# A change to a kernel

A Trainium2 kernel in raw Bass. Each change is traced through the code before it is run; then its result is given, and at the end why.

## The inputs

The reference program's inputs, by name, type and shape:

~~~text
L0_attn_hidden_states: float32 [2, 1024, 128]
L0_attn_ln_w: float32 [128]
L0_attn_ln_b: float32 [128]
L0_attn_in_proj_w: float32 [128, 512]
L0_attn_in_proj_b: float32 [512]
L0_attn_conv_w: float32 [256, 4]
L0_attn_conv_b: float32 [256]
L0_attn_x_proj_w: float32 [256, 96]
L0_attn_dt_proj_w: float32 [64, 256]
L0_attn_dt_proj_b: float32 [256]
L0_attn_A_log: float32 [256, 16]
L0_attn_D: float32 [256]
L0_attn_out_proj_w: float32 [256, 128]
L0_attn_out_proj_b: float32 [128]
L0_ffn_w1_w: float32 [512, 128]
L0_ffn_w1_s: float32 [512]
L0_ffn_w2_w: float32 [512, 128]
L0_ffn_w2_s: float32 [512]
L0_ffn_h1_w: float32 [512, 512]
L0_ffn_h1_s: float32 [512]
L0_ffn_h2_w: float32 [512, 512]
L0_ffn_h2_s: float32 [512]
L0_ffn_w3_w: float32 [128, 512]
L0_ffn_w3_s: float32 [128]
L1_attn_w_qkv: float32 [3072, 128]
L1_attn_w_out: float32 [128, 1024]
L1_attn_b_out: float32 [128]
L1_ffn_input_ids: int32 [2, 64]
L1_ffn_gate_w: float32 [16, 128]
L1_ffn_gate_b: float32 [16]
L1_ffn_w13: float32 [16, 128, 128]
L1_ffn_w2: float32 [16, 128, 64]
L1_ffn_w13_s: float32 [128, 128]
L1_ffn_w2_s: float32 [128, 64]
~~~

## The kernel

This version passes the check below. Parts that the changes do not touch are left out, as marked.

~~~python
from contextlib import ExitStack
import concourse.bass as bass
from concourse import mybir
F32 = mybir.dt.float32
F32R = mybir.dt.float32r
BF16 = mybir.dt.bfloat16
U32 = mybir.dt.uint32
ALU = mybir.AluOpType
ACT = mybir.ActivationFunctionType
AX = mybir.AxisListType
P = 128
BATCH = 2
SEQ = 1024
TOK = BATCH * SEQ
CH = 512
NCH = TOK // CH
# ... lines 17 to 33 left out
HD = 64
# ... lines 35 to 37 left out
BLK = SEQ // P
NH = BATCH * HEADS
LAST = NH - 1
ATTN_SUMS = NH // 2 + 1
SLOTS = 5
COLS = [slice(ch * CH, (ch + 1) * CH) for ch in range(NCH)]
HALF = [slice(h * CH, (h + 1) * CH) for h in range(2)]
# ... lines 45 to 52 left out
ACT_EVENTS = (
    "norm_squared", "norm_logs",
# ... lines 55 to 57 left out
    "moe_w_hi", "moe_xn_hi", "moe_scores", "moe_silu", "moe_comb_hi", "moe_hi",
    "at_wv_hi", "at_xn_hi", "at_qk_hi", "at_v_hi", "at_sum", "at_dev", "at_exp", "at_pv_out",
)
DVE_EVENTS = (
    "consts", "norm_centred", "norm_done", "norm_scaled",
# ... lines 63 to 69 stand in the diff
POOL_EVENTS = (
    "ffn_in_parts", "ffn_lo", "mb_zeros", "mb_soft", "mb_dtx", "mb_silu", "mb_gated", "mb_hc", "moe_pair_rows", "moe_w_lo", "moe_xn_lo", "moe_lo",
    "at_wv_lo", "at_v_ones", "at_spare", "at_w_hi", "at_w_lo", "at_lo", "at_norm",
# ... lines 73 to 83 left out
        self.eng, self.met = engine, {}
    def wait_ge(self, sem, value):
        if value > self.met.get(sem.name, 0):
            self.eng.wait_ge(sem, value)
            self.met[sem.name] = value
def load_logs(act):
# ... lines 90 to 95 stand in the diff
    pe.eng.matmul(out, w_lo, x_hi, start=False, stop=False)
    return pe.eng.matmul(out, w_hi, x_lo, start=False, stop=last)
def norm_mean(pe, c, ps, src):
    pe.eng.matmul(ps, c.mean_mat[:], src, start=True, stop=True).then_inc(c.sem["norm_mean"])
def norm_centre(dve, c, n, ps, src, dst):
    dve.wait_ge(c.sem["norm_mean"], n + 1)
    dve.eng.tensor_tensor(dst, src, ps, ALU.subtract).then_inc(c.sem["norm_centred"])
def norm_square(act, c, n, dst, inv):
    act.wait_ge(c.sem["norm_centred"], n + 1)
    act.eng.activation(inv, dst, ACT.Square).then_inc(c.sem["norm_squared"])
def norm_variance(pe, c, n, ps, inv):
    pe.wait_ge(c.sem["norm_squared"], n + 1)
    pe.eng.matmul(ps, c.mean_mat[:], inv, start=True, stop=True).then_inc(c.sem["norm_var"])
def norm_inverse(act, c, n, ps, inv, sq):
    logs = c.sem["norm_logs"]
    act.wait_ge(c.sem["norm_var"], n + 1)
    act.eng.activation(inv, ps, ACT.Ln, bias=c.eps[:, 0:1]).then_inc(logs)
    act.wait_ge(logs, 3 * n + 1)
    act.eng.activation(inv, inv, ACT.Exp, scale=-0.5).then_inc(logs)
    act.wait_ge(logs, 3 * n + 2)
    act.eng.activation(sq, inv, ACT.Square).then_inc(logs)
def norm_finish(dve, c, n, ps, dst, inv, sq):
    done = c.sem["norm_done"]
    dve.wait_ge(c.sem["norm_logs"], 3 * n + 3)
    dve.eng.scalar_tensor_tensor(sq, ps, c.eps[:, 0:1], sq, ALU.add, ALU.mult).then_inc(done)
    dve.wait_ge(done, 3 * n + 1)
    dve.eng.scalar_tensor_tensor(sq, sq, 3.0, inv, ALU.subtract, ALU.mult).then_inc(done)
    dve.wait_ge(done, 3 * n + 2)
    dve.eng.scalar_tensor_tensor(dst, dst, -0.5, sq, ALU.mult, ALU.mult).then_inc(done)
# ... lines 125 to 134 left out
def ffn_bank(first, step, m, j):
    at = {"gate": 2 * (j * KH + m), "up": 2 * (j * KH + m) + 1, "h1": 16 + j * KH + m, "h2": 24 + j * KH + m, "out": 32 + j}
    return (first // 2 * FFN_TAKES + at[step]) % 6
def ffn_bank_free(pe, c, t, first, step, m, j):
    at = {"gate": 2 * (j * KH + m), "up": 2 * (j * KH + m) + 1, "h1": 16 + j * KH + m, "h2": 24 + j * KH + m, "out": 32 + j}
    place = first // 2 * FFN_TAKES + at[step] - 6
    if place < 0:
        return
    pair, at = divmod(place, FFN_TAKES)
# ... lines 144 to 150 left out
def ffn_pe(c, m_, t):
    pe, sem, w = c.pe, c.sem, c.ffn_parts
    n0 = 4 * t
    for j in range(2):
        if t == 0:
            pe.wait_ge(sem[f"x_load{j}"], 16)
# ... lines 157 to 162 stand in the diff
            for m in range(KH):
                cut = slice(m * P, (m + 1) * P)
                u = ffn_u(t, first, m, j)
                x = (m_.xn_hi[:, COLS[ch]], m_.xn_lo[:, COLS[ch]])
# ... lines 167 to 169 left out
                products(pe, m_.ps[ffn_bank(first, "gate", m, j)], True, True,
# ... lines 171 to 173 left out
                products(pe, m_.ps[ffn_bank(first, "up", m, j)], True, True,
                         [part[:, cut] for part in w["w2"]], x).then_inc(sem["ffn_up"])
        for layer, name in enumerate(("h1", "h2")):
# ... lines 177 to 180 left out
            for j in range(2):
                for m in range(KH):
                    hi, lo = m_.parts[layer][j]
                    ps = m_.ps[ffn_bank(first, name, m, j)]
# ... lines 185 to 191 left out
                    if layer == 0 and first + 2 < NCH and slot == 0:
                        for i in range(2):
                            if t == 0:
                                pe.wait_ge(sem[f"x_load{first + 2 + i}"], 16)
                            pe.wait_ge(sem["norm_done"], 3 * (n0 + first + i) + 1)
# ... lines 197 to 211 left out
def ffn_act(c, m_, t):
    act, sem = c.act, c.sem
    n0 = 4 * t
# ... lines 215 to 219 left out
    if t == 0:
        act.wait_ge(sem["ffn_h1_load"], 16)
        act.eng.activation(c.ffn_parts["h1"][0][:], m_.raw["h1"][:], ACT.Copy).then_inc(sem["ffn_w_hi"])
        act.wait_ge(sem["ffn_load"], c.ffn_load_count)
    for first in range(0, NCH, 2):
# ... lines 225 to 232 left out
        for layer, (name, s) in enumerate((("h1", c.sh1), ("h2", c.sh2))):
            for j in range(2):
                for m in range(KH):
# ... lines 236 to 248 left out
                    if t == 0 and first == 0 and layer == 0 and slot in FFN_LATE_HI:
                        k = FFN_LATE_HI[slot]
                        act.eng.activation(c.ffn_parts[k][0][:], m_.raw[k][:], ACT.Copy).then_inc(sem["ffn_w_hi"])
    act.wait_ge(sem["x_ffn"], (t + 1) * NCH)
def ffn_dve(c, m_, t):
    dve, sem = c.dve, c.sem
    n0 = 4 * t
    def split_xn(i, ch):
        dve.wait_ge(sem["norm_done"], 3 * (n0 + ch) + 3)
        dve.eng.tensor_copy(m_.xn_hi[:, COLS[ch]], m_.xn[i]).then_inc(sem["ffn_xn_hi"])
        dve.wait_ge(sem["ffn_xn_hi"], t * NCH + ch + 1)
        dve.eng.tensor_tensor(m_.xn_lo[:, COLS[ch]], m_.xn[i], m_.xn_hi[:, COLS[ch]].bitcast(F32),
                              ALU.subtract).then_inc(sem["ffn_xn_lo"])
    def split_hidden(v, j, layer, m):
        hi = m_.parts[layer][j][0]
        dve.eng.tensor_copy(hi[:, m, :], m_.hid[v % FFN_V % 4][:]).then_inc(sem["ffn_hi"])
# ... lines 265 to 271 left out
    if t == 0:
        dve.wait_ge(sem["ffn_load"], c.ffn_load_count)
        dve.eng.tensor_scalar(c.half_s3[:], c.half_s3[:], 0.5, None, ALU.mult).then_inc(sem["ffn_w_lo"])
        dve.wait_ge(sem["ffn_w_lo"], 1)
    for first in range(0, NCH, 2):
        for j in range(2):
            for m in range(KH):
# ... lines 279 to 283 left out
                dve.eng.scalar_tensor_tensor(
                    m_.hid[v % FFN_V % 4][:], m_.ps[ffn_bank(first, "up", m, j)], c.s2[:, m:m + 1],
                    m_.silu[u % FFN_U % 3][:], ALU.mult, ALU.mult).then_inc(sem["ffn_prod"])
# ... lines 287 to 326 left out
    pool, sem = c.pool, c.sem
# ... lines 328 to 350 left out
def ffn(nc, c, t):
    with ExitStack() as mem:
        def sb(name, shape, dt=F32, where=mem):
            return where.enter_context(nc.sbuf_tensor(f"{name}_{t}", shape, dt))
        m = Core()
        xn = sb("ffn_xn", [P, 2, CH])
        m.xn = [xn[:, j, :] for j in range(2)]
        m.xn_hi = sb("ffn_xn_hi", [P, TOK], F32R)
        m.xn_lo = sb("ffn_xn_lo", [P, TOK], F32R)
        scratch = sb("ffn_scratch", [P, 4, CH])
        m.inv = [scratch[:, 2 * j, :] for j in range(2)]
        m.sq = [scratch[:, 2 * j + 1, :] for j in range(2)]
        m.silu = [sb(f"ffn_silu{i}", [P, CH]) for i in range(3)]
        m.hid = [sb(f"ffn_hid{i}", [P, CH]) for i in range(4)]
        banks = [mem.enter_context(nc.psum_tensor(f"ffn_ps{i}_{t}", [P, CH], F32))[:] for i in range(8)]
        m.norm_ps, m.ps = banks[0:2], banks[2:8]
# ... lines 367 to 388 left out
MB_PREP = (
# ... lines 390 to 445 left out
    pe, sem = c.pe, c.sem
# ... lines 447 to 451 left out
        ps = mb_bank(m, b, p)
# ... lines 453 to 489 left out
        second, ch = MB_FACTORS[n]
# ... lines 491 to 534 left out
        ps = m.c_ps if b and h else m.banks[3]
# ... lines 536 to 550 left out
    for ch in range(3):
        pe.eng.matmul(m.banks[ch], c.mean_mat[:], c.x[:, COLS[ch]], start=True, stop=True).then_inc(sem["mb_mean"])
    for ch in range(2):
        variance(ch)
    pe.eng.matmul(m.banks[3], c.mean_mat[:], c.x[:, COLS[3]], start=True, stop=True).then_inc(sem["mb_mean"])
    for ch in range(2, NCH):
# ... lines 557 to 598 left out
def mamba_act(c, m):
    act, sem = c.act, c.sem
# ... lines 601 to 603 left out
    def inverse(pair):
        logs = sem["mb_norm_logs"]
        act.wait_ge(sem["mb_var"], 2 * pair + 2)
        act.wait_ge(sem["mb_zeros"], 7)
        act.eng.activation(m.inverse[pair], m.var_ps[pair], ACT.Ln, bias=m.norm_eps[:, 0:1]).then_inc(logs)
        act.wait_ge(logs, 3 * pair + 1)
        act.eng.activation(m.inverse[pair], m.inverse[pair], ACT.Exp, scale=-0.5).then_inc(logs)
        act.wait_ge(logs, 3 * pair + 2)
        act.eng.activation(m.factor[pair], m.inverse[pair], ACT.Square).then_inc(logs)
    def x_out(b, p):
        _, eb, h = MB_PREP[b][p]
# ... lines 615 to 621 left out
    def gate_out(b, p):
        _, eb, h = MB_PREP[b][p]
# ... lines 624 to 629 left out
    def conv_out(p):
        _, eb, h = MB_PREP[1][p]
        out, at = sem["mb_conv_out"], 3 * (eb * 2 + h)
# ... lines 633 to 637 left out
        act.eng.activation(sigmoid, mb_bank(m, 1, p), ACT.Tanh, scale=0.5, bias=m.half_conv_b[:, eb:eb + 1]).then_inc(out)
        act.wait_ge(out, at + 2)
        act.eng.activation(sigmoid, sigmoid, ACT.Identity, scale=0.5, bias=0.5).then_inc(out)
    def rank_out(b, p):
        h = MB_PREP[b][p][2]
        ps = mb_bank(m, b, p)
# ... lines 644 to 647 left out
    def z_out(b, p):
        _, eb, h = MB_PREP[b][p]
        ps, g = mb_bank(m, b, p), b * EB + eb
# ... lines 651 to 659 left out
        act.eng.activation(m.e_of[g], m.e_of[g], ACT.Exp, scale=-1.0).then_inc(sem["mb_logs"])
# ... lines 661 to 673 left out
        act.eng.activation(m.log_of[g], m.e_of[g], ACT.Ln, bias=1.0).then_inc(sem["mb_logs"])
# ... lines 675 to 693 left out
    for ch in range(3):
# ... lines 695 to 762 left out
def mamba_dve(c, m):
    dve, sem = c.dve, c.sem
    def factor(pair):
        done = sem["mb_norm"]
# ... lines 767 to 800 left out
        ch = 2 * b + h
# ... lines 802 to 812 left out
    for ch in range(NCH):
# ... lines 814 to 822 left out
    for ch in range(2):
# ... lines 824 to 827 left out
    for ch in range(2, NCH):
# ... lines 829 to 831 left out
    for ch in range(2):
        first_norm(ch)
    dt, soft = m.dt[0][:, 0, :], m.dtx[0][:, 0, :]
    for h in range(2):
# ... lines 836 to 842 left out
        dve.eng.tensor_tensor(dt[:, part], dt[:, part], soft[:, part], ALU.add).then_inc(log1p)
        first_norm(2 + h)
    for h in range(2):
        dve.wait_ge(log1p, 3 * h + 3)
        dve.wait_ge(sem["mb_logs"], 2 + h + 1)
        dve.eng.tensor_tensor(dt[:, HALF[h]], dt[:, HALF[h]], m.log1p[:, HALF[h]], ALU.add).then_inc(log1p)
    dve.wait_ge(log1p, 8)
    dve.eng.tensor_tensor(soft, dt, m.xs[0][:, 0, :], ALU.mult).then_inc(log1p)
# ... lines 851 to 854 left out
    for i in range(MB_ITEMS):
# ... lines 856 to 861 left out
        dve.eng.tensor_tensor(m.u_ps[:], m.dtx[b][:, eb, :], m.b_ps[:], ALU.mult).then_inc(sem["mb_input"])
# ... lines 863 to 870 left out
        dve.eng.tensor_tensor_scan(m.state[i % MB_STATES_HELD], m.d_a[i % MB_DECAYS], m.u_ps[:], 0.0,
                                   ALU.mult, ALU.add).then_inc(sem["mb_scan"])
# ... lines 873 to 878 left out
def mamba_pool(c, m):
    pool, sem = c.pool, c.sem
    soft, zeros = sem["mb_soft"], sem["mb_zeros"]
    def gate_block(b, eb):
        pool.wait_ge(sem["mb_skip"], EB * b + eb + 1)
        pool.wait_ge(sem["mb_sigmoid"], 5 + 2 * b + eb)
        for h in range(2):
            pool.eng.tensor_tensor(m.dtx[b][:, eb, HALF[h]], m.dtx[b][:, eb, HALF[h]], m.gate[b][eb][:, HALF[h]],
                                   ALU.mult).then_inc(sem["mb_gated"])
# ... lines 888 to 894 left out
    for i in range(MB_ITEMS):
        pool.wait_ge(sem["mb_scan"], i + 1)
        pool.wait_ge(sem["mb_c_out"], 2 * i + 2)
        pool.eng.tensor_tensor(m.state[i % MB_STATES_HELD], m.state[i % MB_STATES_HELD], m.c_sb[i % 3],
                               ALU.mult).then_inc(sem["mb_hc"])
        if i in MB_SUMS[0]:
# ... lines 901 to 903 left out
            pool.eng.tensor_tensor(m.dtx[b][:, eb, :], m.e_of[g], m.dtx[b][:, eb, :], ALU.add).then_inc(soft)
        if i in MB_SUMS[1]:
# ... lines 906 to 908 left out
            pool.eng.tensor_tensor(m.dt[b][:, eb, :], m.dt[b][:, eb, :], m.dtx[b][:, eb, :], ALU.add).then_inc(soft)
        if i in MB_SUMS[2]:
# ... lines 911 to 914 left out
            pool.eng.tensor_tensor(m.dt[b][:, eb, :], m.dt[b][:, eb, :], m.log_of[g], ALU.add).then_inc(soft)
        if i in MB_DTX:
# ... lines 917 to 920 left out
            pool.eng.tensor_tensor(m.dtx[b][:, eb, :], m.dt[b][:, eb, :], m.xs[b][:, eb, :],
                                   ALU.mult).then_inc(sem["mb_dtx"])
        if i in MB_SILU:
# ... lines 924 to 926 left out
            pool.eng.tensor_tensor(m.xs[1][:, eb, HALF[h]], m.xs[1][:, eb, HALF[h]], sigmoid,
                                   ALU.mult).then_inc(sem["mb_silu"])
# ... lines 929 to 932 left out
def mamba(nc, c):
    with ExitStack() as mem:
        def sb(name, shape, dt=F32):
            return mem.enter_context(nc.sbuf_tensor(name, shape, dt))
# ... lines 937 to 940 left out
        m.xn = sb("mb_xn", [P, TOK])
# ... lines 942 to 958 left out
        m.inverse = [work[:, MB_DECAYS, HALF[pair]] for pair in range(2)]
        m.factor = [work[:, MB_DECAYS + 1, HALF[pair]] for pair in range(2)]
        m.sel = work[:, MB_DECAYS + 2, HALF[0]].rearrange("p (k q) -> p k q", q=P)
        m.pack = work[:, MB_DECAYS + 2, CH:CH + 2 * P].rearrange("p (k q) -> p k q", q=P)
# ... lines 963 to 966 left out
        tiles = [mem.enter_context(nc.psum_tensor(f"mb_{k}_ps", [P, 2 * CH], F32)) for k in ("y", "c", "b", "u")]
        m.banks = [tile[:, HALF[h]] for tile in tiles for h in range(2)]
        m.y_ps, _, m.b_ps, m.u_ps = tiles
        m.c_ps = m.banks[2]
        m.var_ps = m.banks[4:6]
        m.factor_ps = [m.banks[k] for k in (6, 7, 6, 7, 4, 5, 6, 7)]
# ... lines 973 to 982 left out
MOE_LATE_LOADS = {
    "experts_w2": (P, PAIRS, P), "shared_in": (P, 2 * INTER), "shared_w2": (INTER, P), "pair_rows": (P, PAIRS, P),
# ... lines 985 to 991 stand in the diff
    if g == 0:
        return 0, 1, 4
# ... lines 994 to 1005 stand in the diff
    else:
        g = take // 3
        while 3 * g - g // (PAIRS + 1) > take:
            g -= 1
        while 3 * (g + 1) - (g + 1) // (PAIRS + 1) <= take:
            g += 1
        kind = ("gate", "up", "spread")[take - (3 * g - g // (PAIRS + 1))]
    if kind == "gate":
        pe.wait_ge(c.sem["moe_silu"], g0 + g + 1)
    else:
        ch, p = divmod(g, PAIRS + 1)
        if p == PAIRS:
            pe.wait_ge(c.sem["moe_prod"], g0 + g + 1)
        elif kind == "up":
            pe.wait_ge(c.sem["moe_mult"], t * NCH * PAIRS + ch * PAIRS + p + 1)
        else:
# ... lines 1022 to 1028 stand in the diff
    def mean(ch):
        if t:
            pe.wait_ge(sem["x_attn"], NH // 2 - 1 if ch < 2 else NH // 2 + ch - 2)
        norm_mean(pe, c, m.banks[ch], c.x[:, COLS[ch]])
    def variance(ch):
        norm_variance(pe, c, n0 + ch, m.banks[4 + ch], m.inv[ch])
    for ch in range(3):
        mean(ch)
    variance(0)
    mean(3)
    for ch in range(1, NCH):
# ... lines 1040 to 1046 stand in the diff
        mm.then_inc(sem["moe_logits"])
    def expert_in(g):
        ch, p = divmod(g, PAIRS + 1)
        x = (m.xn_hi[:, COLS[ch]], m.xn_lo[:, COLS[ch]])
# ... lines 1051 to 1055 left out
            rows = slice(0, P)
            w_gate = [w[:, p, :] for w in m.parts["gate_in"]]
            w_up = [w[:, p, :] for w in m.parts["up_in"]]
# ... lines 1059 to 1068 stand in the diff
        products(pe, m.ring[up_bank][rows, :], True, True, w_up, x).then_inc(sem["moe_up"])
    def turn(ch):
        pe.wait_ge(sem["moe_route"], MOE_ROUTE * (NCH * t + ch + 1))
        if ch < 2:
            pe.wait_ge(sem["moe_scores"], 2 * t + ch + 1)
        else:
            pe.wait_ge(sem["x_moe"], t * NCH + ch - 1)
        for i in range(CT):
            mm = pe.eng.transpose(m.banks[ch % 2][:, i * P:(i + 1) * P], m.comb[:, ch * CT + i, :], c.ident[:])
        mm.then_inc(sem["moe_turned"])
    def spread(g):
        ch, p = divmod(g, PAIRS + 1)
        pe.wait_ge(sem["moe_pair_rows"], t + 1)
        pe.wait_ge(sem["moe_comb_lo"], t * NCH + ch + 1)
# ... lines 1083 to 1085 left out
    def expert_out(g):
        ch, p = divmod(g, PAIRS + 1)
# ... lines 1088 to 1090 left out
        if p == 0 and ch >= 2:
            pe.wait_ge(sem["x_moe"], t * NCH + ch - 2 + 1)
        pe.wait_ge(sem["moe_w_lo"], len(MOE_W) * t + (5 if p == PAIRS else 3))
        pe.wait_ge(sem["moe_comb_lo"], t * NCH + ch + 1)
        pe.wait_ge(sem["moe_lo"], t * MOE_G + g + 1)
# ... lines 1096 to 1116 stand in the diff
def moe_act(c, m, t):
    act, sem = c.act, c.sem
    n0 = 8 + 8 * t
    g0 = t * MOE_G
    def split_weights(i):
        k = MOE_W[i]
        act.wait_ge(sem["moe_load"], 16 * len(MOE_EARLY_LOADS) * (t + 1))
        if k in MOE_LATE_LOADS:
# ... lines 1125 to 1131 stand in the diff
        act.wait_ge(sem["moe_gate"], g0 + g + 1)
        if g >= 3:
            act.wait_ge(sem["moe_prod"], g0 + g - 3 + 1)
        act.eng.activation(m.silu[g % 3][rows, :], m.ring[moe_banks(g)[0]][rows, :], ACT.Silu).then_inc(sem["moe_silu"])
    def round_hidden(g):
        rows = slice(0, INTER if g % (PAIRS + 1) == PAIRS else P)
        act.wait_ge(sem["moe_prod"], g0 + g + 1)
# ... lines 1139 to 1141 left out
    def turned_out(ch):
        act.wait_ge(sem["moe_turned"], t * NCH + ch + 1)
        act.eng.activation(m.comb_t[:, COLS[ch]], m.banks[ch % 2], ACT.Copy).then_inc(sem["moe_comb_hi"])
    def square(ch):
        norm_square(act, c, n0 + ch, m.xn[:, COLS[ch]], m.inv[ch])
    def inverse(ch):
        norm_inverse(act, c, n0 + ch, m.banks[4 + ch], m.inv[ch], m.sq[ch])
    load_logs(act)
    square(0)
    square(1)
# ... lines 1152 to 1179 stand in the diff
                               ACT.Sigmoid).then_inc(sem["moe_scores"])
        if (ch := moe_turn_due(g)) is not None:
            turned_out(ch)
    round_hidden(MOE_G - 1)
    act.wait_ge(sem["x_moe"], (t + 1) * NCH)
def moe_dve(c, m, t):
    dve, sem = c.dve, c.sem
# ... lines 1187 to 1194 stand in the diff
        dve.wait_ge(sem["moe_load"], 16 * len(MOE_EARLY_LOADS) * (t + 1))
        dve.wait_ge(sem["moe_scores"], 2 * t + min(ch, 1) + 1)
        cols = slice(ch * CT * EXPERTS, (ch + 1) * CT * EXPERTS)
        if ch == 0:
            steps = sem["moe_start"]
            dve.eng.tensor_scalar(m.scores_flat[:, cols], m.scores_flat[:, cols], 1.0, None, ALU.add).then_inc(steps)
            dve.wait_ge(steps, 3 * t + 2)
            dve.eng.reciprocal(m.scores_flat[:, cols], m.scores_flat[:, cols]).then_inc(steps)
            dve.wait_ge(steps, 3 * t + 3)
        dve.eng.tensor_tensor(m.biased_flat[:, cols], m.scores_flat[:, cols], m.loads["gate_b"][:, cols],
                              ALU.add).then_inc(route)
        dve.wait_ge(route, r + 1)
        for i in range(ch * CT, (ch + 1) * CT):
            dve.eng.max(m.top[:, i, :], m.biased[:, i, :]).then_inc(route)
        dve.wait_ge(route, r + 1 + CT)
        for i in range(ch * CT, (ch + 1) * CT):
            dve.eng.max_index(m.top_at[:, i, :], m.top[:, i, :], m.biased[:, i, :]).then_inc(route)
        dve.wait_ge(route, r + 1 + 2 * CT)
        dve.eng.tensor_copy(m.top_f[:, tiles, :], m.top_at[:, tiles, 0:TOPK]).then_inc(route)
    def weigh(ch):
        r = MOE_ROUTE * (NCH * t + ch) + 2 * CT
        tiles = slice(ch * CT, (ch + 1) * CT)
        dve.wait_ge(route, r + 2)
        dve.eng.tensor_tensor(
            m.hits[:],
            m.loads["expert_no"][:].rearrange("p (a e k) -> p a e k", a=1, k=1).to_broadcast([P, CT, EXPERTS, TOPK]),
            m.top_f[:, tiles, :].rearrange("p t (a k) -> p t a k", a=1).to_broadcast([P, CT, EXPERTS, TOPK]),
            ALU.is_equal).then_inc(route)
        dve.wait_ge(route, r + 3)
        dve.eng.tensor_reduce(m.biased[:, tiles, :], m.hits[:], AX.X, ALU.add).then_inc(route)
        dve.wait_ge(route, r + 4)
        dve.eng.tensor_tensor(m.biased[:, tiles, :], m.biased[:, tiles, :], m.scores[:, tiles, :], ALU.mult).then_inc(route)
        dve.wait_ge(route, r + 5)
        dve.eng.tensor_reduce(m.total[:, tiles], m.biased[:, tiles, :], AX.X, ALU.add).then_inc(route)
        dve.wait_ge(route, r + 6)
        dve.eng.reciprocal(m.total[:, tiles], m.total[:, tiles]).then_inc(route)
        dve.wait_ge(route, r + 7)
        dve.wait_ge(sem["moe_start"], 3 * t + 1)
        for start in (0, REST):
            dve.eng.scalar_tensor_tensor(
                m.comb[:, tiles, start:start + EXPERTS], m.biased[:, tiles, :], 0.5 * ROUTE_SCALE,
                m.total[:, tiles].rearrange("p (t a) -> p t a", a=1).to_broadcast([P, CT, EXPERTS]),
                ALU.mult, ALU.mult).then_inc(route)
    def rest_of_turned(ch):
        dve.wait_ge(sem["moe_comb_hi"], t * NCH + ch + 1)
        dve.eng.tensor_tensor(m.comb_t[REST:REST + EXPERTS, COLS[ch]], m.banks[ch % 2][REST:REST + EXPERTS, :],
                              m.comb_t[REST:REST + EXPERTS, COLS[ch]].bitcast(F32),
                              ALU.subtract).then_inc(sem["moe_comb_lo"])
    def add_out(ch):
        dve.wait_ge(sem["moe_down"], g0 + (ch + 1) * (PAIRS + 1))
        dve.eng.tensor_tensor(c.x[:, COLS[ch]], c.x[:, COLS[ch]], m.banks[ch % 2], ALU.add).then_inc(sem["x_moe"])
    for ch in range(3):
# ... lines 1247 to 1261 stand in the diff
        gate_bank, up_bank, spread_bank = moe_banks(g)
        prod, silu = m.prod[g % 3][rows, :], m.silu[g % 3][rows, :]
        dve.wait_ge(sem["moe_up"], g0 + g + 1)
        dve.wait_ge(sem["moe_silu"], g0 + g + 1)
        if g >= 3:
            dve.wait_ge(sem["moe_lo"], g0 + g - 3 + 1)
        if p == PAIRS:
            dve.eng.scalar_tensor_tensor(prod, m.ring[up_bank][rows, :], 0.5, silu,
                                         ALU.mult, ALU.mult).then_inc(sem["moe_prod"])
        else:
            i = (t * NCH + ch) * PAIRS + p
            dve.eng.tensor_tensor(prod, silu, m.ring[up_bank], ALU.mult).then_inc(sem["moe_mult"])
# ... lines 1274 to 1289 stand in the diff
    pool, sem = c.pool, c.sem
    g0 = t * MOE_G
    def split_weights(i):
# ... lines 1293 to 1300 stand in the diff
        split_weights(i)
    pool.wait_ge(sem["moe_pair_rows"], t + 1)
    pool.wait_ge(sem["moe_w_lo"], len(MOE_W) * (t + 1))
    for g in range(MOE_G):
        rows = slice(0, INTER if g % (PAIRS + 1) == PAIRS else P)
        hi, lo = m.hid[g % 5]
# ... lines 1307 to 1317 stand in the diff
        def sb(name, shape, dt=F32):
            return mem.enter_context(nc.sbuf_tensor(f"{name}_{t}", shape, dt))
        m = Core()
        m.xn = sb("moe_xn", [P, TOK])
        m.xn_hi = sb("moe_xn_hi", [P, TOK], F32R)
        m.xn_lo = sb("moe_xn_lo", [P, TOK], F32R)
        scratch = sb("moe_scratch", [P, 2, TOK])
        m.inv = [scratch[:, 0, COLS[ch]] for ch in range(NCH)]
        m.sq = [scratch[:, 1, COLS[ch]] for ch in range(NCH)]
# ... lines 1327 to 1338 left out
        m.silu = [sb(f"moe_silu{i}", [P, CH]) for i in range(3)]
        m.prod = [sb(f"moe_prod{i}", [P, CH]) for i in range(3)]
        m.hid = [(sb(f"moe_hid_hi{i}", [P, CH], F32R), sb(f"moe_hid_lo{i}", [P, CH], F32R)) for i in range(5)]
# ... lines 1342 to 1352 left out
        m.banks = [mem.enter_context(nc.psum_tensor(f"moe_ps{i}_{t}", [P, CH], F32))[:] for i in range(8)]
# ... lines 1354 to 1376 left out
    at = due(t, AT_OUT)
# ... lines 1378 to 1407 left out
    sem = c.sem
# ... lines 1409 to 1428 left out
def attention_norm_pe(c, m):
    pe, sem = c.pe, c.sem
    for ch in range(3):
        norm_mean(pe, c, m.mean_ps[ch], c.x[:, COLS[ch]])
    for ch in range(2):
        norm_variance(pe, c, 12 + ch, m.var_ps[ch], m.inv[ch])
    norm_mean(pe, c, m.mean_ps[3], c.x[:, COLS[3]])
    for ch in range(2, NCH):
# ... lines 1437 to 1442 stand in the diff
    act.wait_ge(sem["norm_done"], 3 * (12 + ch) + 3)
    act.eng.activation(m.xn_hi[:, COLS[ch]], m.xn[:, COLS[ch]], ACT.Copy).then_inc(sem["at_xn_hi"])
def attention_norm_act(c, m):
    act = c.act
    load_logs(act)
    for ch in range(2):
        norm_square(act, c, 12 + ch, m.xn[:, COLS[ch]], m.inv[ch])
    norm_square(act, c, 14, m.xn[:, COLS[2]], m.inv[2])
    norm_inverse(act, c, 12, m.var_ps[0], m.inv[0], m.sq[0])
    norm_inverse(act, c, 13, m.var_ps[1], m.inv[1], m.sq[1])
    norm_square(act, c, 15, m.xn[:, COLS[3]], m.inv[3])
    for ch in range(2):
        attention_round_xn(c, m, ch)
    norm_inverse(act, c, 14, m.var_ps[2], m.inv[2], m.sq[2])
def attention_later_norm_act(c, m):
    act, sem = c.act, c.sem
    norm_inverse(act, c, 15, m.var_ps[3], m.inv[3], m.sq[3])
    for ch in range(2, NCH):
# ... lines 1461 to 1465 left out
def attention_rest_of_xn(c, m, ch):
    dve, sem = c.dve, c.sem
    dve.wait_ge(sem["at_xn_hi"], ch + 1)
    dve.eng.tensor_tensor(m.xn_lo[:, COLS[ch]], m.xn[:, COLS[ch]], m.xn_hi[:, COLS[ch]].bitcast(F32),
                          ALU.subtract).then_inc(sem["at_xn_lo"])
def attention_norm_dve(c, m):
    dve = c.dve
    for ch in range(NCH):
        norm_centre(dve, c, 12 + ch, m.mean_ps[ch], c.x[:, COLS[ch]], m.xn[:, COLS[ch]])
    for ch in range(2):
        norm_finish(dve, c, 12 + ch, m.var_ps[ch], m.xn[:, COLS[ch]], m.inv[ch], m.sq[ch])
    for ch in range(2):
        attention_rest_of_xn(c, m, ch)
def attention_later_norm_dve(c, m):
    dve, sem = c.dve, c.sem
    for ch in range(2, NCH):
        norm_finish(dve, c, 12 + ch, m.var_ps[ch], m.xn[:, COLS[ch]], m.inv[ch], m.sq[ch])
    for ch in range(2, NCH):
# ... lines 1484 to 1494 left out
def split_head_weights(c, m, h):
    pool, sem = c.pool, c.sem
# ... lines 1497 to 1501 left out
    pool.eng.tensor_tensor(lo[:], raw[:], hi[:].bitcast(F32), ALU.subtract).then_inc(sem["at_w_lo"])
def attention_norm_pool(c, m):
    pool, sem = c.pool, c.sem
    pool.wait_ge(sem["x_moe"], NCH)
# ... lines 1506 to 1512 left out
def attention_later_norm_pool(c, m):
    pool, sem = c.pool, c.sem
    pool.wait_ge(sem["at_wv_hi"], 1)
    pool.wait_ge(sem["at_xn_lo"], NCH)
    pool.eng.tensor_tensor(m.wv_lo[:], m.wv_raw[:], m.wv_hi[:].bitcast(F32), ALU.subtract).then_inc(sem["at_wv_lo"])
# ... lines 1518 to 1521 left out
def attention_norm_sp(c, m):
    sp, sem = c.sp, c.sem
    sp.wait_ge(sem["x_moe"], NCH)
# ... lines 1525 to 1528 left out
def attention_sp(c, m):
    sp, sem = c.sp, c.sem
# ... lines 1531 to 1534 left out
    def move_parts(h):
        q, k = m.Q[h % SLOTS], m.K[h % SLOTS]
        done = sem[f"parts_move{h % 2}"]
# ... lines 1538 to 1542 left out
        sp.eng.dma_start(q[shift, MAIN, :].bitcast(F32), zeros).then_inc(done, 16)
        sp.eng.dma_start(k[mask, MAIN, :].bitcast(F32), zeros).then_inc(done, 16)
        sp.wait_ge(sem["at_qk_hi"], h + 1)
        hi, lo = m.qk_hi[:].bitcast(F32), m.qk_lo[:].bitcast(F32)
        sp.eng.dma_start(q[low, CROSS, :].bitcast(F32), hi[low, :]).then_inc(done, 16)
        sp.eng.dma_start(q[high, MAIN, :].bitcast(F32), hi[low, :]).then_inc(done, 16)
        sp.eng.dma_start(k[high, :, :].bitcast(F32),
                         hi[high, :].rearrange("p (a q) -> p a q", a=1).to_broadcast([HD, 2, SEQ])).then_inc(done, 16)
        sp.wait_ge(sem["at_qk_lo"], h + 1)
        sp.eng.dma_start(q[high, CROSS, :].bitcast(F32), lo[low, :]).then_inc(done, 16)
        sp.eng.dma_start(k[low, CROSS, :].bitcast(F32), lo[high, :]).then_inc(done, 16)
# ... lines 1554 to 1586 left out
def attention_pe(c, m):
    pe, sem = c.pe, c.sem
# ... lines 1589 to 1592 left out
        ps = slot("qk", h)
# ... lines 1594 to 1603 left out
        ps = slot("values", g, part)
# ... lines 1605 to 1617 left out
        ps = slot("scores", h, blk)
# ... lines 1619 to 1644 left out
        ps = slot("best", h, blk)
# ... lines 1646 to 1658 left out
        ps = slot("turned_scores", h, blk)
# ... lines 1660 to 1667 left out
    def weigh(h, blk):
        e = h * BLK + blk
        g, i = h // GROUP, h % GROUP
        with_ones = m.v_hi[:, blk, i, :, :]
        pe.wait_ge(sem["at_hi"], e + 1)
        pe.wait_ge(sem["at_v_ones"], 1)
        pe.wait_ge(sem["at_v_lo"], 2 * g + 1 + blk // (BLK // 2))
        if blk == 0 and h:
            pe.wait_ge(sem["at_pv_out"], h)
        for hf in range(2):
            pe.eng.matmul(m.pv_ps[:, HALF[hf]], with_ones, m.e_hi[e % 3][:, HALF[hf]], start=(blk == 0), stop=False)
        for hf in range(2):
            pe.eng.matmul(m.pv_ps[0:HD, HALF[hf]], m.v_lo[:, blk, i, :], m.e_hi[e % 3][:, HALF[hf]],
                          start=False, stop=False)
        pe.wait_ge(sem["at_lo"], e + 1)
        for hf in range(2):
            mm = pe.eng.matmul(m.pv_ps[:, HALF[hf]], with_ones, m.e_lo[e % 3][:, HALF[hf]],
                               start=False, stop=(blk == BLK - 1))
        mm.then_inc(sem["at_pv"])
    def project_out(h):
        pair = h % HEADS // 2
        ps = slot("out", h)
        pe.wait_ge(sem["attn_out_load"], 16)
        pe.wait_ge(sem["at_norm"], min(h + 1, LAST))
        slot_free(pe, c, m, "out", h)
        for hf in range(2):
            if h == LAST:
                pe.wait_ge(sem["at_last_norm"], hf + 1)
            mm = pe.eng.matmul(ps[:, HALF[hf]], m.w_out[:, pair, :], m.heads_out[:, HALF[hf]], start=True, stop=True)
            if h == LAST or hf:
                mm.then_inc(sem["at_out"])
    for t in range(AT_FIRST, AT_LAST):
# ... lines 1700 to 1710 left out
            turn_mask(at[0])
        if at := due(t, AT_SHIFT):
# ... lines 1713 to 1724 stand in the diff
        return m.ps[m.slot_no[kind, h, k] % 3]
    def round_qk(h):
# ... lines 1727 to 1740 left out
        ps = slot("scores", h, blk)
# ... lines 1742 to 1751 left out
    def last_inverses():
        act.wait_ge(sem["at_ones"], 2)
        for hf in range(2):
            act.eng.activation(m.last_inv[HD:, HALF[hf]], m.pv_ps[HD:, HALF[hf]], ACT.Ln,
                               bias=m.tiny[HD:, 0:1]).then_inc(sem["at_pv_out"])
            act.wait_ge(sem["at_pv_out"], LAST + 2 * hf + 1)
# ... lines 1758 to 1787 left out
def attention_dve(c, m):
    dve, sem = c.dve, c.sem
# ... lines 1790 to 1794 left out
    def rest_of_qk(h):
# ... lines 1796 to 1798 left out
        dve.eng.tensor_tensor(m.qk_lo[:], slot("qk", h)[:], m.qk_hi[:].bitcast(F32),
                              ALU.subtract).then_inc(sem["at_qk_lo"])
    def rest_of_values(g, part):
        blks = slice(part * (BLK // 2), (part + 1) * (BLK // 2))
        dve.wait_ge(sem["at_v_hi"], 2 * g + part + 1)
        dve.eng.tensor_tensor(m.v_lo[:, blks, :, :].rearrange("p b h d -> p (b h) d"),
                              slot("values", g, part)[:].rearrange("p (h d) -> p h d", d=HD),
                              m.v_hi[:, blks, :, 0, :].rearrange("p b h d -> p (b h) d").bitcast(F32),
                              ALU.subtract).then_inc(sem["at_v_lo"])
# ... lines 1808 to 1820 left out
    def first_stats(h):
# ... lines 1822 to 1825 left out
        dve.eng.tensor_reduce(a["row_sum"][:], a["diag"][:], AX.X, ALU.add).then_inc(stats)
    def negate_mean(h):
        a = of(h)
        dve.wait_ge(sem["at_mean"], h + 1)
        dve.eng.tensor_scalar(a["neg_mean"][:], slot("mean", h)[:, 0:1], -1.0 / SEQ, None, ALU.mult).then_inc(stats)
    def keeps(h):
        r, a = STATS * h, of(h)
        dve.wait_ge(sem["at_square"], h + 1)
        dve.eng.tensor_scalar(a["limit"][:], slot("square", h)[:, 0:1], Z_THRESH ** 2 / (SEQ - 1), None,
                              ALU.mult).then_inc(stats)
# ... lines 1836 to 1838 left out
        dve.eng.tensor_scalar(a["keep"][:], a["dev2"][:], a["limit"][:, 0:1], a["varies"][:, 0:1],
                              ALU.is_le, ALU.mult).then_inc(stats)
        dve.wait_ge(stats, r + 6)
        dve.eng.tensor_scalar(a["dropped"][:], a["keep"][:], -BIG, BIG, ALU.mult, ALU.add).then_inc(stats)
# ... lines 1843 to 1848 left out
    def shift_rows(h):
# ... lines 1850 to 1853 left out
        dve.eng.tensor_tensor(m.shift_rows[h % 2][:], slot("turn_shift", h)[0:BLK, 0:P], m.mask_rows[h % 2][:].bitcast(F32),
                              ALU.add).then_inc(sem["at_shift"])
    def last_norm():
        done = sem["at_recip"]
        for hf in range(2):
            r = 2 * LAST + 2 * hf
            inv, step = m.last_inv[HD:, HALF[hf]], m.last_step[HD:, HALF[hf]]
            dve.wait_ge(sem["at_pv_out"], LAST + 2 * hf + 2)
            dve.wait_ge(sem["at_norm"], LAST)
            dve.eng.tensor_tensor(step, m.pv_ps[HD:, HALF[hf]], inv, ALU.mult).then_inc(done)
            dve.wait_ge(done, r + 1)
            dve.eng.scalar_tensor_tensor(step, step, 2.0, inv, ALU.subtract, ALU.mult).then_inc(done)
            dve.wait_ge(done, r + 2)
# ... lines 1867 to 1870 left out
    for t in range(AT_FIRST, AT_LAST):
# ... lines 1872 to 1884 left out
        if (h := pair_due(t - 1)) is not None:
# ... lines 1886 to 1900 left out
            else:
                dve.wait_ge(sem["x_attn"], h // 2)
                dve.eng.tensor_tensor(c.x[:, cols], c.x[:, cols], slot("out", h)[:], ALU.add).then_inc(sem["x_attn"])
# ... lines 1904 to 1924 left out
def attention_pool(c, m):
    pool, sem = c.pool, c.sem
    def norms_before(t):
        return min(max(t - AT_NORM + BLK - 1, 0) // BLK, LAST)
    for t in range(AT_FIRST, AT_LAST):
# ... lines 1930 to 1937 left out
        if at := due(t, AT_TURNED, BLK):
# ... lines 1939 to 1943 left out
            pool.eng.tensor_tensor(m.e_lo[e % 3][:], m.e[e % 2][:], m.e_hi[e % 3][:].bitcast(F32),
                                   ALU.subtract).then_inc(sem["at_lo"])
        if (at := due(t, AT_NORM)) and at[0] < LAST:
# ... lines 1947 to 1955 left out
            pool.eng.tensor_tensor(m.heads_out[place, :], m.pv_sb[0:HD, :], m.recips[:],
                                   ALU.mult).then_inc(sem["at_norm"])
    pool.wait_ge(sem["x_attn"], ATTN_SUMS)
def attention(nc, c):
    with ExitStack() as mem:
        def sb(name, shape, dt=F32, where=mem):
            return where.enter_context(nc.sbuf_tensor(name, shape, dt))
# ... lines 1963 to 1968 left out
        m.xn_hi = sb("at_xn_hi", [P, TOK], F32R)
        m.xn_lo = sb("at_xn_lo", [P, TOK], F32R)
# ... lines 1971 to 1975 left out
        m.ps = [mem.enter_context(nc.psum_tensor(f"at_ps{i}", [P, 2 * CH], F32)) for i in range(3)]
# ... lines 1977 to 2011 left out
        m.slot_order, m.slot_no = attention_slots()
# ... lines 2013 to 2017 left out
def build(nc, a, out):
    c = Core()
    with ExitStack() as mem:
        def sb(name, shape, dt=F32, where=mem):
            return where.enter_context(nc.sbuf_tensor(name, shape, dt))
        c.sem = {name: mem.enter_context(nc.semaphore(name))
                 for name in (*PE_EVENTS, *ACT_EVENTS, *DVE_EVENTS, *POOL_EVENTS, *DMA_EVENTS)}
# ... lines 2025 to 2028 left out
        c.ones_bf = sb("ones_bf", [P, P], BF16)
        c.ident = sb("ident", [P, P])
        c.eps = sb("eps", [P, 1])
        c.neg_big = sb("neg_big", [P, 1])
        for ch in range(NCH):
# ... lines 2034 to 2041 left out
        nc.vector.memset(c.eps[:], EPS).then_inc(c.sem["consts"])
        nc.vector.memset(c.neg_big[:], -BIG).then_inc(c.sem["consts"])
# ... lines 2044 to 2049 stand in the diff
            def later(name, shape):
                tile = sb(name, shape, where=early)
                c.mamba_loads.append((tile, name))
                return tile
            shapes = {"w1": [P, HID], "w2": [P, HID], "h1": [P, KH, HID], "h2": [P, KH, HID], "w3": [P, KH, P]}
            c.ffn_parts = {k: tuple(sb(f"{k}_{part}", shape, F32R, early) for part in ("hi", "lo"))
# ... lines 2056 to 2085 left out
        for ch in range(NCH):
            c.sp.wait_ge(c.sem["x_moe"], NCH + ch + 1)
# ... lines 2088 to 2100 left out
        for event in ("den_move", "recip_move", "recip_spread"):
            c.sp.wait_ge(c.sem[event], 16 * LAST)
# ... lines 2103 to 2160 left out
~~~

## The check

Each version is built for the chip and then run in the instruction-level simulator with its race detector on. The run must end, and the outputs must be finite and agree with the reference within bounds. A version can fail by a data race, a semaphore race, a deadlock, NaN or inf, wrong values, a read of memory that it has not written, or a refusal by the build. The simulator fills memory that was never written with NaN and refuses most reads of bytes that still belong to an earlier tile. The race detector takes semaphore waits and drains, with what follows from them, as order. Queue order serves between TensorE's matmuls and transposes, except in the row-tile case below; on another engine it does not order a compute instruction's write after an earlier compute instruction's read, whatever the distance. It also counts as data races, when nothing orders them, two engines on one PSUM bank and 32-partition quadrant, reads included; two matmuls from different row tiles of one tiling mode into one bank and quadrant; and two Pool instructions in which different Q7 cores both read or both write the same 16 partitions, the cores being counted from each operand's start partition. A wait on an engine's compute instruction covers its earlier compute instructions. Most reads of SBUF or PSUM bytes last written under another tensor's name are refused, padding included.

## Change 1, to the kernel above

~~~diff
--- before.py
+++ after.py
@@ -63,7 +63,7 @@
     "ffn_w_lo", "ffn_xn_hi", "ffn_xn_lo", "ffn_prod", "ffn_hi", "x_ffn",
     "mb_pick", "mb_start", "mb_centred", "mb_norm", "mb_xn", "mb_first_norm", "mb_conv_dve", "mb_bc",
     "mb_log1p", "mb_input", "mb_scan", "mb_skip", "x_mamba",
-    "moe_start", "moe_first_xn_lo", "moe_route", "moe_comb_lo", "moe_mult", "moe_prod", "x_moe",
+    "moe_start", "moe_route", "moe_comb_lo", "moe_mult", "moe_prod", "x_moe",
     "at_xn_lo", "at_ones", "at_qk_lo", "at_v_lo", "at_diag", "at_stats", "at_best_out", "at_mask", "at_shift", "at_hi",
     "at_recip", "at_last_norm", "x_attn",
 )
@@ -90,6 +90,11 @@
     act.eng.preload_act_table_set("natural_log_exp_and_others")
 def load_tanh(act):
     act.eng.preload_act_table_set("exp_and_others")
+def fill_wait(pe, c, bank, n):
+    for _ in range(n):
+        pe.eng.matmul(bank.rearrange("p (a q) -> p a q", q=P), c.ones_bf[:],
+                      c.ones_bf[:].rearrange("p (a q) -> p a q", a=1).to_broadcast([P, CH // P, P]),
+                      start=True, stop=True)
 def products(pe, out, first, last, w, x):
     (w_hi, w_lo), (x_hi, x_lo) = w, x
     pe.eng.matmul(out, w_hi, x_hi, start=first, stop=False)
@@ -157,6 +162,7 @@
         norm_mean(pe, c, m_.norm_ps[j], c.x[:, COLS[j]])
     for j in range(2):
         norm_variance(pe, c, n0 + j, m_.norm_ps[j], m_.inv[j])
+    fill_wait(pe, c, m_.ps[0], 20)
     for first in range(0, NCH, 2):
         for j in range(2):
             ch = first + j
@@ -985,7 +991,8 @@
 }
 CT = TILES // NCH
 MOE_ROUTE = 2 * CT + 9
-MOE_LOGITS_AT, MOE_SCORES_AT, MOE_ROUTE_AT, MOE_TURN_AT = 2, 3, 4, 6
+MOE_LOGITS_AT, MOE_SCORES_AT = 2, 3
+MOE_ROUTE_AT, MOE_TURN_AT = (4, 2, 2), (7, 6, 6)
 def moe_banks(g):
     ch, p = divmod(g, PAIRS + 1)
     take = 3 * g - ch
@@ -994,12 +1001,17 @@
     if g == 1:
         return 2, 3, 5
     return take % 6, (take + 1) % 6, (take + 2) % 6
+def moe_norm_done(t, ch, step):
+    n = 3 * (8 + 8 * t)
+    if ch == 0:
+        return n + step + 1
+    return n + 3 + ch if step == 0 else n + 3 + (NCH - 1) + 2 * (ch - 1) + step
 def moe_bank_free(pe, c, t, take):
     take -= 6
     g0 = t * MOE_G
     if take < 0:
         if take >= -4:
-            pe.wait_ge(c.sem["norm_done"], 3 * (8 + 8 * t + take + 4) + 1)
+            pe.wait_ge(c.sem["norm_done"], moe_norm_done(t, take + 4, 0))
         return
     if take < 6:
         kind, g = (("gate", 0), ("up", 0), ("gate", 1), ("up", 1), ("spread", 0), ("spread", 1))[take]
@@ -1022,7 +1034,7 @@
             pe.wait_ge(c.sem["moe_prod"], g0 + g + 1)
 def moe_turn_due(g):
     ch, p = divmod(g, PAIRS + 1)
-    return ch + 1 if p == MOE_TURN_AT and ch + 1 < NCH else None
+    return ch + 1 if ch + 1 < NCH and p == MOE_TURN_AT[ch] else None
 def moe_pe(c, m, t):
     pe, sem = c.pe, c.sem
     n0 = 8 + 8 * t
@@ -1040,7 +1052,7 @@
         variance(ch)
     def logits(ch):
         pe.wait_ge(sem["moe_load"], 16 * len(MOE_EARLY_LOADS) * (t + 1))
-        pe.wait_ge(sem["norm_done"], 3 * (n0 + ch) + 3)
+        pe.wait_ge(sem["norm_done"], moe_norm_done(t, ch, 2))
         for i in range(ch * CT, (ch + 1) * CT):
             mm = pe.eng.matmul(m.logits_ps[min(ch, 1)][:, i * EXPERTS:(i + 1) * EXPERTS], m.xn[:, i * P:(i + 1) * P],
                                m.loads["gate_w"][:], start=True, stop=True)
@@ -1059,10 +1071,7 @@
         gate_bank, up_bank, _ = moe_banks(g)
         take = 2 * g if g < 2 else 3 * g - ch
         pe.wait_ge(sem["moe_w_lo"], len(MOE_W) * t + (4 if p == PAIRS else 2))
-        if ch:
-            pe.wait_ge(sem["moe_xn_lo"], t * (NCH - 1) + ch)
-        else:
-            pe.wait_ge(sem["moe_first_xn_lo"], t + 1)
+        pe.wait_ge(sem["moe_xn_lo"], t * NCH + ch + 1)
         moe_bank_free(pe, c, t, take)
         products(pe, m.ring[gate_bank][rows, :], True, True, w_gate, x).then_inc(sem["moe_gate"])
         moe_bank_free(pe, c, t, take + 1)
@@ -1096,21 +1105,23 @@
         products(pe, m.banks[ch % 2], p == 0, p == PAIRS, [part[rows] for part in w],
                  (hi[rows, :], lo[rows, :])).then_inc(sem["moe_down"])
     logits(0)
+    fill_wait(pe, c, m.banks[3], 18)
     expert_in(0)
     turn(0)
     expert_in(1)
+    fill_wait(pe, c, m.banks[2], 6)
     for g in range(MOE_G):
         if g >= 2:
             expert_in(g)
         if g % (PAIRS + 1) < PAIRS:
             spread(g)
-        if g == MOE_LOGITS_AT:
-            for ch in range(1, NCH):
-                logits(ch)
         if (ch := moe_turn_due(g)) is not None:
             turn(ch)
         if g >= 2:
             expert_out(g - 2)
+        if g == MOE_LOGITS_AT:
+            for ch in range(1, NCH):
+                logits(ch)
     for g in range(MOE_G - 2, MOE_G):
         expert_out(g)
     pe.wait_ge(sem["x_moe"], (t + 1) * NCH)
@@ -1125,7 +1136,7 @@
             act.wait_ge(sem["moe_late_load"], 16 * len(MOE_LATE_LOADS) * (t + 1))
         act.eng.activation(m.parts[k][0][:], m.weights[k][:], ACT.Copy).then_inc(sem["moe_w_hi"])
     def round_xn(ch):
-        act.wait_ge(sem["norm_done"], 3 * (n0 + ch) + 3)
+        act.wait_ge(sem["norm_done"], moe_norm_done(t, ch, 2))
         act.eng.activation(m.xn_hi[:, COLS[ch]], m.xn[:, COLS[ch]], ACT.Copy).then_inc(sem["moe_xn_hi"])
     def silu(g):
         rows = slice(0, INTER if g % (PAIRS + 1) == PAIRS else P)
@@ -1152,28 +1163,26 @@
     inverse(0)
     square(2)
     square(3)
+    split_weights(0)
     round_xn(0)
+    split_weights(1)
     act.wait_ge(sem["moe_logits"], NCH * t + 1)
     act.eng.activation(m.scores_flat[:, 0:CT * EXPERTS], m.logits_ps[0][:, 0:CT * EXPERTS], ACT.Exp,
                        scale=-1.0).then_inc(sem["moe_scores"])
-    split_weights(0)
-    split_weights(1)
-    inverse(1)
-    inverse(2)
+    for ch in range(1, NCH):
+        inverse(ch)
+    silu(0)
     turned_out(0)
-    inverse(3)
-    silu(0)
     for i in range(2, len(MOE_W)):
         split_weights(i)
-    round_xn(1)
     silu(1)
     for g in range(MOE_G):
         if g >= 2:
             silu(g)
         if g >= 1:
             round_hidden(g - 1)
-        if 1 <= g < NCH - 1:
-            round_xn(g + 1)
+        if 1 <= g < NCH:
+            round_xn(g)
         if g == MOE_SCORES_AT:
             act.wait_ge(sem["moe_logits"], NCH * (t + 1))
             act.eng.activation(m.scores_flat[:, CT * EXPERTS:], m.logits_ps[1][:, CT * EXPERTS:],
@@ -1187,8 +1196,16 @@
     n0 = 8 + 8 * t
     g0 = t * MOE_G
     route = sem["moe_route"]
-    def finish(ch):
-        norm_finish(dve, c, n0 + ch, m.banks[4 + ch], m.xn[:, COLS[ch]], m.inv[ch], m.sq[ch])
+    def finish(ch, steps):
+        done, inv, sq, xn = sem["norm_done"], m.inv[ch], m.sq[ch], m.xn[:, COLS[ch]]
+        if 0 in steps:
+            dve.wait_ge(sem["norm_logs"], 3 * (n0 + ch) + 3)
+            dve.eng.scalar_tensor_tensor(sq, m.banks[4 + ch], c.eps[:, 0:1], sq, ALU.add, ALU.mult).then_inc(done)
+        if 1 in steps:
+            dve.wait_ge(done, moe_norm_done(t, ch, 0))
+            dve.eng.scalar_tensor_tensor(sq, sq, 3.0, inv, ALU.subtract, ALU.mult).then_inc(done)
+            dve.wait_ge(done, moe_norm_done(t, ch, 1))
+            dve.eng.scalar_tensor_tensor(xn, xn, -0.5, sq, ALU.mult, ALU.mult).then_inc(done)
     def find_top(ch):
         r = MOE_ROUTE * (NCH * t + ch)
         tiles = slice(ch * CT, (ch + 1) * CT)
@@ -1247,15 +1264,12 @@
         norm_centre(dve, c, n0 + ch, m.banks[ch], c.x[:, COLS[ch]], m.xn[:, COLS[ch]])
     dve.eng.memset(m.comb[:], 0.0).then_inc(sem["moe_start"])
     norm_centre(dve, c, n0 + 3, m.banks[3], c.x[:, COLS[3]], m.xn[:, COLS[3]])
-    finish(0)
-    dve.wait_ge(sem["moe_xn_hi"], NCH * t + 1)
-    dve.eng.tensor_tensor(m.xn_lo[:, COLS[0]], m.xn[:, COLS[0]], m.xn_hi[:, COLS[0]].bitcast(F32),
-                          ALU.subtract).then_inc(sem["moe_first_xn_lo"])
+    finish(0, (0, 1))
     find_top(0)
     weigh(0)
-    finish(1)
+    for ch in range(1, NCH):
+        finish(ch, (0,))
     rest_of_turned(0)
-    finish(2)
     for g in range(MOE_G):
         ch, p = divmod(g, PAIRS + 1)
         rows = slice(0, INTER if p == PAIRS else P)
@@ -1274,16 +1288,17 @@
             dve.wait_ge(sem["moe_mult"], i + 1)
             dve.wait_ge(sem["moe_spread"], i + 1)
             dve.eng.tensor_tensor(prod, prod, m.ring[spread_bank], ALU.mult).then_inc(sem["moe_prod"])
-        if g == 0:
-            finish(3)
+        if g < NCH - 1:
+            finish(g + 1, (1,))
         if p == 1 and ch:
             add_out(ch - 1)
-        if p == MOE_ROUTE_AT and ch + 1 < NCH:
-            find_top(ch + 1)
-        if p == MOE_ROUTE_AT + 1 and ch + 1 < NCH:
-            weigh(ch + 1)
-        if p == MOE_TURN_AT + 1 and ch + 1 < NCH:
-            rest_of_turned(ch + 1)
+        if ch + 1 < NCH:
+            if p == MOE_ROUTE_AT[ch]:
+                find_top(ch + 1)
+            if p == MOE_ROUTE_AT[ch] + 1:
+                weigh(ch + 1)
+            if p == MOE_TURN_AT[ch] + 1:
+                rest_of_turned(ch + 1)
     add_out(NCH - 1)
     dve.wait_ge(sem["x_moe"], (t + 1) * NCH)
 def moe_pool(c, m, t):
@@ -1293,8 +1308,13 @@
         hi, lo = m.parts[MOE_W[i]]
         pool.wait_ge(sem["moe_w_hi"], len(MOE_W) * t + i + 1)
         pool.eng.tensor_tensor(lo[:], m.weights[MOE_W[i]][:], hi[:].bitcast(F32), ALU.subtract).then_inc(sem["moe_w_lo"])
+    def rest_of_xn(ch):
+        pool.wait_ge(sem["moe_xn_hi"], t * NCH + ch + 1)
+        pool.eng.tensor_tensor(m.xn_lo[:, COLS[ch]], m.xn[:, COLS[ch]], m.xn_hi[:, COLS[ch]].bitcast(F32),
+                               ALU.subtract).then_inc(sem["moe_xn_lo"])
     for i in range(2):
         split_weights(i)
+    rest_of_xn(0)
     pool.wait_ge(sem["moe_late_load"], 16 * len(MOE_LATE_LOADS) * (t + 1))
     pool.eng.tensor_copy(m.pair_rows[:], m.loads["pair_rows"][:]).then_inc(sem["moe_pair_rows"])
     for i in range(2, len(MOE_W)):
@@ -1307,11 +1327,8 @@
         pool.wait_ge(sem["moe_hi"], g0 + g + 1)
         pool.eng.tensor_tensor(lo[rows, :], m.prod[g % 3][rows, :], hi[rows, :].bitcast(F32),
                                ALU.subtract).then_inc(sem["moe_lo"])
-        if g + 1 < NCH:
-            ch = g + 1
-            pool.wait_ge(sem["moe_xn_hi"], t * NCH + ch + 1)
-            pool.eng.tensor_tensor(m.xn_lo[:, COLS[ch]], m.xn[:, COLS[ch]], m.xn_hi[:, COLS[ch]].bitcast(F32),
-                                   ALU.subtract).then_inc(sem["moe_xn_lo"])
+        if 1 <= g < NCH:
+            rest_of_xn(g)
     pool.wait_ge(sem["x_moe"], (t + 1) * NCH)
 def moe(nc, c, t):
     with ExitStack() as mem:
@@ -1437,6 +1454,7 @@
         pe.wait_ge(sem["norm_done"], 3 * (12 + ch - 2) + 1)
         norm_variance(pe, c, 12 + ch, m.var_ps[ch], m.inv[ch])
     pe.wait_ge(sem["norm_centred"], 12 + NCH)
+    fill_wait(pe, c, m.ps[1][:, HALF[0]], 7)
     pe.wait_ge(sem["at_xn_lo"], 2)
 def attention_round_xn(c, m, ch):
     act, sem = c.act, c.sem
@@ -1713,12 +1731,16 @@
             turn_shift(at[0])
         if at := due(t, AT_QK):
             project(at[0])
+            if at[0] == 0:
+                fill_wait(pe, c, m.ps[2][:, HALF[0]], 48)
         if at := group_due(t):
             values(*at)
         if (h := pair_due(t)) is not None:
             project_out(h)
         if at := due(t, AT_PV, BLK):
             weigh(*at)
+            if at == (LAST, BLK - 1):
+                fill_wait(pe, c, m.ps[(m.slot_no["out", LAST, 0] + 1) % 3][:, HALF[0]], 15)
 def attention_act(c, m):
     act, sem = c.act, c.sem
     def slot(kind, h, k=0):
@@ -2044,6 +2066,8 @@
         nc.vector.memset(c.ones_bf[:], 1.0).then_inc(c.sem["consts"])
         for engine in (c.pe, c.act, c.dve):
             engine.wait_ge(c.sem["consts"], 4)
+        with nc.psum_tensor("first_ps", [P, CH], F32) as first_ps:
+            fill_wait(c.pe, c, first_ps[:], 8)
         c.pe.wait_ge(c.sem["ident_load"], 16)
         c.dve.wait_ge(c.sem["ident_load"], 16)
         with ExitStack() as early:
~~~

### Trace

1. Hunks in order.
- Events: `moe_first_xn_lo` is dropped from the DVE list.
- New `fill_wait`: n bf16 matmuls of `c.ones_bf` into a passed bank, `start=True`, no increment.
- `ffn_pe`: 20 fills into `m_.ps[0]`, i.e. `banks[2]`.
- Constants: `MOE_ROUTE_AT`, `MOE_TURN_AT` become tuples per chunk; `moe_norm_done` renumbers `norm_done`; `moe_bank_free`, `logits` and `round_xn` use it.
- `moe_turn_due` indexes the tuple.
- `expert_in`: one `moe_xn_lo` wait, `t * NCH + ch + 1`.
- `moe_pe` body: 18 fills into `m.banks[3]`, 6 into `m.banks[2]`; `logits(1..3)` moves after `expert_out`.
- `moe_act`: splits, inverses, `silu(0)`, `turned_out(0)` and `round_xn` are reordered.
- `moe_dve`: `finish` is split into steps; the xn_lo work leaves DVE.
- `moe_pool`: `rest_of_xn(0..3)`.
- Attention: fills into `m.ps[1]`, `m.ps[2]` and an out-related slot.
- `build`: 8 fills into `first_ps`.

2. `fill_wait` operands. The output is `[P, 4, 128]` over a 512-column fp32 bank, 2 KiB, one bank. The moving operand is `ones_bf` broadcast to `[P, 4, 128]`, the stationary is bf16 `[P, P]`. Both are in SBUF, and the output is in PSUM, which the Trainium skill names as TensorE's only target. `ones_bf` is memset under its own name, and PE waits `consts` 4 before the first fill. That closes the operands, and `first_ps` is touched by PE alone.

3. `norm_done` numbering in moe. With n = 3*(8+8t), for t=0 n=24. DVE order: `finish(0, (0, 1))` gives 25, 26, 27. Then step 0 of chunks 1, 2, 3 gives 28, 29, 30; the formula `n + 3 + ch` agrees. In the g loop `finish(g + 1, (1,))` gives 31, 32 for chunk 1, 33, 34 and 35, 36. The formula for chunk 1, step 1 is 24+3+3+0+1 = 31; for chunk 3, step 2 it is 30+4+2 = 36. The total stays 12, so attention's `3 * (12 + ...)` still starts at 36. The counts hold.

4. `moe_xn_lo`: is it still sourced once? Pool now makes chunk 0 after `split_weights(0)`, `(1)`, then chunks 1..3 at g=1..3. That is 4 per t, matching `t * NCH + ch + 1`. The removed DVE event has no remaining printed waiter.

5. Deadlock at the start? PE `expert_in(0)` needs `moe_w_lo` 2 and `moe_xn_lo` 1. ACT issues split 0, `round_xn(0)` (norm_done 27), split 1, none needing PE beyond the variance. ACT `silu(0)` needs gate 0, which PE issues before `turn(0)`. `turn(0)` needs route and scores 1, both earlier on their engines. DVE `rest_of_turned(0)` needs `turned_out(0)`, after `silu(0)`. No cycle.

6. Middle trip. PE at g=2 issues `expert_in(2)`, `spread(2)`, `expert_out(0)`, then `logits(1..3)`, which needs norm_done 36. DVE reaches `finish(3, (1,))` after prod 2, which needs silu 2, up 2 and spread 2, all issued before the logits. ACT reads the logits at g=3, and `find_top(1)` is at g=4. For the later chunks, `find_top` at p=2 and `weigh` at p=3 precede the turn at p=6. No cycle there. `MOE_TURN_AT[0] + 1` is 8; the value of `PAIRS` is left out.

7. Which physical banks do the experts use? `m.banks` are 8 banks: means in 0..3, variances in 4..7. `m.ring` is defined in a left-out line. `moe_bank_free` makes take 2 (ring 2) wait for the step-0 read of chunk 0's variance, `m.banks[4]`; take 3 waits for chunk 1, takes 4 and 5 for chunks 2 and 3. So ring 2..5 are banks 4..7. Banks 0 and 1 carry `turn` and `expert_out`, leaving ring 0 and 1 as banks 2 and 3.

8. Fill into `m.banks[3]` after `logits(0)`: does DVE still read mean 3 there? `logits(0)` waits norm_done 27. DVE issued `norm_centre` for chunk 3 before `finish(0, ...)`, so that wait covers the read. The next writer is PE's up product of expert 0, on the same queue. Closed by the logits wait.

9. Fill into `m.banks[2]`, six matmuls after `expert_in(1)`. `moe_banks(0)` returns 0, 1, 4, so expert 0's gate went to ring 0 and its up to ring 1. Bank 2 therefore holds one of expert 0's live products, its gate in plain order. The reader is ACT: `act.wait_ge(sem["moe_gate"], g0 + g + 1)`, then `activation(m.silu[0]..., m.ring[0]..., ACT.Silu)` with increment of `moe_silu`. Does PE wait for that read before the fill?

10. PE waits between gate 0 and the fill, t=0:
- `turn(0)`: `moe_route` 1*MOE_ROUTE, from DVE `weigh(0)`, before any use of silu; `moe_scores` 1, from the ACT Exp issued before `inverse(1)` and `silu(0)`.
- `expert_in(1)`: `moe_w_lo` 2 and `moe_xn_lo` 1 from Pool, earlier still; `moe_bank_free` take 2 needs norm_done 25; take 3 needs norm_done 28.
- 28 rests on ACT `inverse(1)`, which precedes `silu(0)` by two more inverses.
None is `moe_silu`, nor follows from it. The first PE wait on `moe_silu` 1 is for take 6, in `expert_in(2)`, after the fill.

11. Could the ring order save it? If ring 0 and 1 were swapped, bank 2 would hold up 0, read by DVE's `moe_mult` instruction in the g=0 trip, which comes even after `rest_of_turned(0)`; PE waits for nothing of that either. Under both orders the fill writes a bank and all quadrants that another engine reads unordered. The skill's PSUM page says such a TensorE write against a ScalarE or VectorE read of one bank and quadrant raises a collision.

12. Other fills. ffn's `m_.ps[0]` precedes the first gate product, on PE, and is apart from `norm_ps`. Attention's `m.ps[1]` fill follows `norm_centred` 16; the mapping of `var_ps` and the slot order are left out, so `ps[2]` and the last slot cannot be settled.

13. Weighing. Counts and cycles hold. The fault of steps 9 to 11 is missing order, present in any schedule: the fill into bank 2 against the read of expert 0's product. In time the read may well finish first, leaving values right, but the detector goes by order. Wrong values would be only the unlucky timing of the same fault. The forecast is a data race in the first moe phase.

Verdict before the run: it fails with a data race (chance of passing: 5 in 100).

### Result

The version failed with a data race.

~~~text
PsumBankConflict: PSUM bank conflict (core 0): Activation READ(moe_ps2_0) and the earlier PE WRITE(moe_ps2_0) both use PSUM bank 2, partitions 0-31, and nothing orders them: the earlier instruction is PE instruction #1640 and engine Activation is only synchronized with PE instructions through #1621.
Prior Instruction I-4803 :  PE Matmult out=[dt.float32@moe_ps2_0_set:[[512, 128], [1, 512]]] in=[dt.bfloat16@ones_bf_set:[[128, 128], [0, 4], [1, 128]], dt.bfloat16@ones_bf_set:[[128, 128], [1, 128]]] start_tensor_calc=True stop_tensor_calc=True tile_size=(128, 128) tile_position=(0, 0) 
Current Instruction I-5370 : ACT Activation wait:S[moe_gate]>=1 out=[dt.float32@moe_silu0_0_set:[[512, 128], [1, 512]]] in=[dt.float32@moe_ps2_0_set:[[512, 128], [1, 512]], 0, 1, 0] func=ActivationFunctionType.Silu  update:S[moe_silu]++1
~~~

## Trying a fix

Steps 9 to 11 found this fault. The Activation READ of moe_ps2_0, waiting only moe_gate 1, is expert 0's Silu; the earlier PE WRITE, #1640, is a fill of ones_bf into m.banks[2], while Activation is synchronized only through PE #1621. The fill needs a bank without a pending reader.

~~~diff
--- before.py
+++ after.py
@@ -1110,5 +1110,5 @@
     turn(0)
     expert_in(1)
-    fill_wait(pe, c, m.banks[2], 6)
+    fill_wait(pe, c, m.banks[1], 6)
     for g in range(MOE_G):
         if g >= 2:
~~~

Bank 1 held mean 1, whose DVE read precedes norm_done 27, awaited in logits(0). If the first logits lie there, turn(0) has awaited their reader. Its next writer, logits(1) or turn(1), is on PE and starts afresh. No count or space changes. The ring lying in banks 2 to 7 fits the message. The left-out attention bank mapping remains the main risk: a later fill there may hide a second conflict. Chance of passing: 84 in 100.

The patched version passed the check.

The run confirms that moving the six fills to `m.banks[1]` clears the conflict, and no second fault appeared; the patched version was not run on a chip. The patch cures the fault, adds no wait and keeps every fill. The forecast rested on left-out lines for the place of the logits and for attention's banks; the run accepts the version as a whole, without testing either hunk alone.

## Why change 1 failed

The check's rule decides the case: two engines on one PSUM bank and 32-partition quadrant need order between them, reads included. Before the change, the first write to bank 2 after expert 0's gate product was take 6, in `expert_in(2)`, and `moe_bank_free` made PE wait there for `moe_silu` 1, which follows the read. The fills came ahead of that wait.

A chip could give wrong values (not run): the fills use `start=True` and overwrite the gate product, and the Trainium skill's PSUM page gives a collision error and wrong reads on overlap.

The trace in hindsight. The forecast before the first run was right. Step 10 decided it, and it holds. Step 7 derived the ring order from `moe_bank_free` because the definition of `m.ring` is left out, and step 9 kept it as "in plain order"; the message settles it, since `silu(0)` reads `moe_ps2_0`. Step 11's swapped order did not arise. Step 12 left attention's slots open; the patched version keeps those fills, so the check accepts them, and likewise the 18 fills into `m.banks[3]`.

To carry over. When filler matmuls are added to keep TensorE busy, find every ScalarE or VectorE access to the chosen PSUM bank in the quadrants that the fillers write, and see that each is ordered before the fillers or after them. The fillers must also not overwrite a product that is still to be read.
